# A change to a kernel

A Trainium2 kernel in raw Bass. Each change is traced through the code before it is run; then its result is given, and at the end why.

## The inputs

The reference program's inputs, by name, type and shape:

~~~text
dense_ctx: float32 [2048, 16]
ids: int32 [2048, 39]
tbl_0: float32 [12500, 16]
tbl_1: float32 [1250, 16]
tbl_2: float32 [1250, 16]
tbl_3: float32 [125000, 16]
tbl_4: float32 [1000, 16]
tbl_5: float32 [125000, 16]
tbl_6: float32 [12500, 16]
tbl_7: float32 [1250, 16]
tbl_8: float32 [1250, 16]
tbl_9: float32 [12500, 16]
tbl_10: float32 [12500, 16]
tbl_11: float32 [12500, 16]
tbl_12: float32 [1000, 16]
tbl_13: float32 [1000, 16]
tbl_14: float32 [1000, 16]
tbl_15: float32 [1250, 16]
tbl_16: float32 [125000, 16]
tbl_17: float32 [1250, 16]
tbl_18: float32 [1000, 16]
tbl_19: float32 [1250, 16]
tbl_20: float32 [1250, 16]
tbl_21: float32 [1250, 16]
tbl_22: float32 [12500, 16]
tbl_23: float32 [125000, 16]
tbl_24: float32 [12500, 16]
tbl_25: float32 [1000, 16]
tbl_26: float32 [1000, 16]
tbl_27: float32 [125000, 16]
tbl_28: float32 [12500, 16]
tbl_29: float32 [12500, 16]
tbl_30: float32 [1250, 16]
tbl_31: float32 [1250, 16]
tbl_32: float32 [125000, 16]
tbl_33: float32 [1000, 16]
tbl_34: float32 [125000, 16]
tbl_35: float32 [1000, 16]
tbl_36: float32 [12500, 16]
tbl_37: float32 [125000, 16]
tbl_38: float32 [1000, 16]
W_top1: float32 [208, 512]
b_top1: float32 [512]
W_top2: float32 [512, 256]
b_top2: float32 [256]
W_top3: float32 [256, 1]
L0_rec_W0: float32 [128, 1521]
L0_rec_b0: float32 [128]
L0_rec_W1: float32 [128, 2496]
L0_rec_b1: float32 [128]
~~~

## The kernel

This version passes the check below. Lines that stand in the diff are not repeated here, as marked.

~~~python
import concourse.bass as bass
from concourse import mybir
from contextlib import ExitStack
B, F, D = 2048, 39, 16
H1, L0, L1 = 64, 128, 128
DENSE, N1, N2 = 16, 512, 256
BT = 128
NBT = B // BT
TD = 4
COLS = TD * BT
TPB = D // TD
TILES = NBT * TPB
GROUPS, PER_GROUP, PARTS = 4, 10, 3
EXTRA = 128 - 3 * F
C0 = 6
# ... lines 16 to 29 stand in the diff
    gained = {s: 0 for s in chosen}
    for h in range(F):
        if h not in gained:
            s = min((x for x in out[h] if x in gained), key=lambda x: gained[x])
            out[h].remove(s)
            out[s].append(h)
            gained[s] += 1
    slots = 3 * C0
    chosen.sort(key=lambda s: -len(out[s]))
    left = [p % F for p in range(3 * F)] + chosen
    chunks = []
    for c in range(C0):
        rows = [out[p % F][3 * c + p // F] for p in range(3 * F)]
        rows += [out[s][slots + c] for s in chosen if slots + c < len(out[s])]
        chunks.append(rows)
    assert len({frozenset((left[p], m)) for rows in chunks for p, m in enumerate(rows)}) == F * (F - 1) // 2
    return left, chunks
def schedule():
    steps = [(0, 0, i) for i in range(C0 // 2)]
    for t in range(TILES):
        here = LAST_STEPS if t == TILES - 1 else STEPS
        steps += [(t + 1 - layer, layer, i) for layer, i in here]
    return steps
def layer1_chunks(i):
    g = 2 * (i % 2)
    return [(g, i // 2), (g + 1, i // 2)]
def dlrm_cin_program(nc, dense_t, ids, tables, w0_a, w0_b, b0, w1, b1, wt1, bt1, wt2, bt2, wt3,
                     sel_pairs, sel_left, sel_layer1, identity, out):
    f32, f32r, bf16, i32 = mybir.dt.float32, mybir.dt.float32r, mybir.dt.bfloat16, mybir.dt.int32
    ALU, ACT = mybir.AluOpType, mybir.ActivationFunctionType
    left, chunks0 = layer0_pairs()
    rows0 = [len(rows) for rows in chunks0]
    order = schedule()
    number = {s: n for n, s in enumerate(order)}
    split_steps = [n for n, (_, layer, i) in enumerate(order) if (layer, i) in SPLIT]
    plain_steps = [n for n, (_, layer, i) in enumerate(order) if (layer, i) not in SPLIT]
    split_rank = {n: k for k, n in enumerate(split_steps)}
# ... lines 67 to 72 stand in the diff
            return value
        assert value > 0
        return bt * per + (value - per)
    def wait(eng, sem, value):
        if not isinstance(value, int) or value > 0:
            eng.wait_ge(sem, value)
    ctx = ExitStack()
    with ctx:
        def sb(name, shape, dt):
            return ctx.enter_context(nc.sbuf_tensor(name, shape, dt))
        def sem(name):
            return ctx.enter_context(nc.semaphore(name))
        ident = sb("ident", [128, 128], bf16)
        sel0 = sb("sel0", [128, C0, 128], bf16)
# ... lines 87 to 96 stand in the diff
        bias1 = sb("bias1", [128, 1], f32)
        top1a = sb("top1a", [128, N1], f32)
        top1b = sb("top1b", [128, N1], f32)
        biast1 = sb("biast1", [128, N1 // 128], f32)
        top2 = sb("top2", [128, N1 // 128, N2], f32)
        biast2 = sb("biast2", [128, N2 // 128], f32)
        top3 = sb("top3", [128, N2 // 128], f32)
        idx = [sb(f"idx{k}", [128, F], i32) for k in range(2)]
        rows = [sb(f"rows{k}", [128, GROUPS * PER_GROUP, D], f32) for k in range(2)]
        one = sb("one", [128, 1], f32)
        settled = sb("settled", [1, 1], f32)
        rest1 = sb("rest1", [128, TD, GROUPS, PER_GROUP], f32)
        rest2 = sb("rest2", [128, TD, GROUPS, PER_GROUP], f32)
        parts = sb("parts", [128, TPB, TD, 128], bf16)
        ep = sb("ep", [128, TPB, COLS], bf16)
        left_e = sb("left_e", [128, NLEFT, COLS], f32)
        squares = sb("squares", [F, NLEFT, COLS], f32)
        y2 = sb("y2", [128, TPB, COLS], f32)
        relu0 = sb("relu0", [128, TPB, COLS], f32)
        relu1 = sb("relu1", [128, TPB, COLS], f32)
        z = sb("z", [128, NZ, 2, COLS], f32)
# ... lines 118 to 138 stand in the diff
        folded = sem("folded")
        w_high = sem("w_high")
        w_ready = sem("w_ready")
        pool_did = sem("pool_did")
        parts_made = sem("parts_made")
        tr_done = sem("tr_done")
        ep_made = sem("ep_made")
        lrep_done = sem("lrep_done")
        left_made = sem("left_made")
        rep_done = sem("rep_done")
# ... lines 149 to 154 stand in the diff
        y2_made = sem("y2_made")
        acc1_read = sem("acc1_read")
        relu_read = [sem(f"relu_read{k}") for k in range(2)]
        feat_made = sem("feat_made")
        h1_done = sem("h1_done")
        h1_made = sem("h1_made")
        h2_done = sem("h2_done")
        h2_made = sem("h2_made")
        s_done = sem("s_done")
        s_made = sem("s_made")
# ... lines 165 to 171 stand in the diff
                sp.dma_start(idx[k][:, :], ids[k * BT:(k + 1) * BT, :]).then_inc(idx_in[k], 16)
            for tile, src in ((ident[:, :], identity), (sel0[:, :, :], sel_pairs), (sela[:, :], sel_left),
                              (sel1[:, :, :], sel_layer1), (bias0[:, :], b0), (bias1[:, :], b1)):
                sp.dma_start(tile, src).then_inc(consts_in, 16)
# ... lines 176 to 181 stand in the diff
                sp.dma_start(tile, src).then_inc(mlp_in, 16)
            with sp.Fori(1, NBT // 2) as pair:
# ... lines 184 to 198 stand in the diff
            per_pair = [0]
            def link(ins):
                links[0] += 1
                ins.then_inc(pool_did, 1)
            def linked(pair):
                if isinstance(pair, int):
                    wait(pool, pool_did, links[0])
                else:
                    pool.wait_ge(pool_did, pair * per_pair[0] + (links[0] - per_pair[0]))
            def settle(pair):
                linked(pair)
                link(nc.gpsimd.tensor_tensor(settled[:, :], one[0:1, :], one[0:1, :], ALU.add))
# ... lines 211 to 286 stand in the diff
                        iteration(pair, k, q)
            nc.gpsimd.memset(one[:, :], 1.0)
            nc.gpsimd.memset(parts[:, :, :, :], 0.0)
            for k in range(2):
                nc.gpsimd.memset(rows[k][:, F:, :], 0.0)
            nc.gpsimd.memset(top1b[:, :], 0.0)
# ... lines 293 to 313 stand in the diff
            with eng.Fori(1, NBT - 1) as bt:
                for q in range(TPB):
                    body(bt, q)
            for q in range(TPB):
                body(NBT - 1, q)
        @block.tensor
# ... lines 320 to 333 stand in the diff
                t, layer, i = order[n]
                wait(pe, z_made, count(bt, n - 1, STEPS_B) if n >= 2 else 0)
                if layer == 0:
                    for c in range(2):
                        last = nc.tensor.matmul(rep[n % 2][:, c, :], sel0[:, 2 * i + c, :], ep[:, t % TPB, :],
                                                start=True, stop=True)
                else:
                    for c, (g, r) in enumerate(layer1_chunks(i)):
                        at = slice(32 * g, 32 * g + PARTS * PER_GROUP)
                        last = nc.tensor.matmul(rep[n % 2][:, c, :], sel1[at, r, :], ep[at, t % TPB, :],
                                                start=True, stop=True)
                last.then_inc(rep_done, 1)
            def products(bt, n):
                t, layer, i = order[n]
                acc = acc1 if layer else acc0
                first, final = i == 0, i == (C1 if layer else C0) // 2 - 1
                if first:
                    wait(pe, acc1_read if layer else acc0_read, count(bt, t, TPB) if t else 0)
                if first and not layer:
# ... lines 353 to 359 stand in the diff
                    if layer:
                        g, r = layer1_chunks(i)[c]
                        chunk = C1 // GROUPS * g + r
                        k = H1 if chunk == C1 - 1 else 128
                        whole, high, low = w1s, w1h, w1l
                    else:
                        chunk, k = 2 * i + c, rows0[2 * i + c]
                        whole, high, low = w0s, w0h, w0l
                    start, stop = first and layer == 1 and c == 0, final and c == 1
                    if n in split_rank:
                        s = split_rank[n] % NZH
                        nc.tensor.matmul(acc, low[0:k, chunk, :], zh[0:k, s, c, :], start=start, stop=False)
                        nc.tensor.matmul(acc, high[0:k, chunk, :], zl[0:k, s, c, :], start=False, stop=False)
                        last = nc.tensor.matmul(acc, high[0:k, chunk, :], zh[0:k, s, c, :],
                                                start=False, stop=stop)
                    else:
                        last = nc.tensor.matmul(acc, whole[0:k, chunk, :],
                                                zp[0:k, plain_rank[n] % NZP, c, :], start=start, stop=stop)
                last.then_inc(w_done, 1)
            def iteration(bt, q):
                t = TPB * (bt if isinstance(bt, int) else 1) + q
                here = LAST_STEPS if t == TILES - 1 else STEPS
                n0 = number[(t + 1 - here[0][0], *here[0])]
                for p in range(len(here)):
                    replicate(bt, n0 + p)
                    if n0 + p >= LAG:
                        products(bt, n0 + p - LAG)
                    if p == P_T and t + 2 < TILES:
# ... lines 388 to 393 stand in the diff
                replicate_left(0, t)
            pe.wait_ge(w_ready, 1)
            for n in range(C0 // 2):
                replicate(0, n)
# ... lines 398 to 436 stand in the diff
                k = split_rank[n]
                act.wait_ge(z_made, count(bt, n + 1, STEPS_B))
                if k >= NZH:
                    act.wait_ge(w_done, count(bt, split_steps[k - NZH] + 1, STEPS_B))
                nc.scalar.activation(zh[:, k % NZH, :, :], z[:, k % NZ, :, :], ACT.Copy).then_inc(zh_made, 1)
            def parts_out(bt, t):
                act.wait_ge(tr_done, count(bt, t + 1, TPB))
                if t >= TPB:
                    act.wait_ge(rep_done, count(bt, number[(t - TPB, 1, C1 // 2 - 1)] + 1, STEPS_B))
                nc.scalar.activation(ep[:, t % TPB, :], tr, ACT.Copy).then_inc(ep_made, 1)
            def left_out(bt, t):
                act.wait_ge(lrep_done, count(bt, t + 1, TPB))
                if t >= NLEFT:
                    act.wait_ge(w_done, count(bt, number[(t - NLEFT, 0, C0 // 2 - 1)] + 1, STEPS_B))
                nc.scalar.activation(left_e[:, t % NLEFT, :], lrep, ACT.Copy)
                nc.scalar.activation(squares[:, t % NLEFT, :], lrep[0:F, :], ACT.Square).then_inc(left_made, 1)
            def layer0_out(bt, t):
                act.wait_ge(w_done, count(bt, number[(t, 0, C0 // 2 - 1)] + 1, STEPS_B))
                if t >= TPB:
# ... lines 456 to 461 stand in the diff
                    .then_inc(acc0_read, 1)
                act.wait_ge(y2_half, count(bt, t + 1, TPB))
                nc.scalar.activation(y2[H1:128, s, :], y2[0:H1, s, :], ACT.Copy).then_inc(y2_made, 1)
            def layer1_out(bt, t):
                act.wait_ge(w_done, count(bt, number[(t, 1, C1 // 2 - 1)] + 1, STEPS_B))
                if t >= TPB:
                    act.wait_ge(relu_read[1], count(bt, (t - TPB) // 2 + 1, 2))
                nc.scalar.activation(relu1[:, t % TPB, :], acc1, ACT.Relu, bias=bias1[:, :])\
                    .then_inc(acc1_read, 1)
            def iteration(bt, q):
                t = TPB * (bt if isinstance(bt, int) else 1) + q
                here = LAST_STEPS if t == TILES - 1 else STEPS
                n0 = number[(t + 1 - here[0][0], *here[0])]
                for p, step in enumerate(here):
                    if t == 0 and step == (1, 0):
                        layer0_out(0, 0)
                    if step in SPLIT:
                        high_part(bt, n0 + p)
                    if p == P_E and t + 2 < TILES:
                        parts_out(bt, t + 2)
                    if p == P_Y1 and t > 0:
                        layer1_out(bt, t - 1)
                    if p == P_Y0 and t + 1 < TILES:
# ... lines 485 to 490 stand in the diff
            act.wait_ge(consts_in, 16 * CONSTS)
            for t in range(2):
                parts_out(0, t)
                left_out(0, t)
            for n in range(C0 // 2):
                if n in split_rank:
# ... lines 497 to 510 stand in the diff
                t, layer, i = order[n]
                dve.wait_ge(rep_done, count(bt, n + 1, STEPS_B))
                if i == 0:
                    dve.wait_ge(y2_made if layer else left_made, count(bt, t + 1, TPB))
# ... lines 515 to 521 stand in the diff
                    if k >= NZP:
                        dve.wait_ge(w_done, count(bt, plain_steps[k - NZP] + 1, STEPS_B))
                    to = zp[:, k % NZP, :, :]
# ... lines 525 to 530 stand in the diff
                    dve.wait_ge(w_done, count(bt, split_steps[k - NZH] + 1, STEPS_B))
                nc.vector.tensor_tensor(zl[:, k % NZH, :, :], z[:, k % NZ, :, :],
                                        zh[:, k % NZH, :, :].bitcast(f32), ALU.subtract).then_inc(zl_made, 1)
            def iteration(bt, q):
                t = TPB * (bt if isinstance(bt, int) else 1) + q
                here = LAST_STEPS if t == TILES - 1 else STEPS
# ... lines 537 to 544 stand in the diff
            nc.vector.tensor_tensor(w0l[:, :, :], w0s[:, 0:C0, :], w0h[:, :, :].bitcast(f32), ALU.subtract)
            nc.vector.tensor_tensor(w1l[:, :, :], w1s[:, :, :], w1h[:, :, :].bitcast(f32), ALU.subtract)\
# ... lines 547 to 568 stand in the diff
    from concourse.bass_utils import run_bass_kernel_spmd
    bf16 = np.dtype("bfloat16")
    left, chunks0 = layer0_pairs()
    def part_row(f, n):
        return 32 * (f // PER_GROUP) + n * PER_GROUP + f % PER_GROUP
    sel_pairs = np.zeros((128, C0, 128), bf16)
    sel_left = np.zeros((128, 128), bf16)
    sel_layer1 = np.zeros((128, C1 // GROUPS, 128), bf16)
    for n in range(PARTS):
        for c, rows in enumerate(chunks0):
            for p, m in enumerate(rows):
                sel_pairs[part_row(m, n), c, p] = 1
        for p, h in enumerate(left):
            sel_left[part_row(h, n), p] = 1
        for m in range(F):
            j = m % PER_GROUP
            sel_layer1[part_row(m, n), j // 2, (j % 2) * H1:(j % 2 + 1) * H1] = 1
    w0 = np.asarray(inputs["L0_rec_W0"])
    w0_a = np.zeros((128, C0 + 1, L0), w0.dtype)
    w0_b = np.zeros((128, C0, L0), w0.dtype)
    for c, rows in enumerate(chunks0):
        for p, m in enumerate(rows):
            w0_a[p, c, :] = w0[:, left[p] * F + m]
            w0_b[p, c, :] = w0[:, m * F + left[p]]
    for m in range(F):
        w0_a[m, C0, :] = w0[:, m * F + m]
    w1 = np.asarray(inputs["L0_rec_W1"])
    rows1 = w1.reshape(L1, H1, F).transpose(2, 1, 0)
    w1_c = np.zeros((C1, 2, H1, L1), w1.dtype)
    w1_c.reshape(2 * C1, H1, L1)[0:F] = rows1
    w1_c = w1_c.reshape(C1, 128, L1).transpose(1, 0, 2)
    arrays = {
        "dense_t": np.asarray(inputs["dense_ctx"]).T,
        "ids": np.asarray(inputs["ids"]),
        **{f"tbl_{f}": np.asarray(inputs[f"tbl_{f}"]) for f in range(F)},
        "w0_a": w0_a, "w0_b": w0_b, "b0": np.asarray(inputs["L0_rec_b0"]).reshape(L0, 1),
        "w1": w1_c, "b1": np.asarray(inputs["L0_rec_b1"]).reshape(L1, 1),
        "wt1": np.asarray(inputs["W_top1"]), "bt1": np.asarray(inputs["b_top1"]).reshape(N1 // 128, 128).T,
        "wt2": np.asarray(inputs["W_top2"]), "bt2": np.asarray(inputs["b_top2"]).reshape(N2 // 128, 128).T,
        "wt3": np.asarray(inputs["W_top3"]).reshape(N2 // 128, 128).T,
        "sel_pairs": sel_pairs, "sel_left": sel_left, "sel_layer1": sel_layer1,
        "identity": np.eye(128, dtype=np.float32).astype(bf16),
    }
    arrays = {n: np.ascontiguousarray(a) for n, a in arrays.items()}
    nc = bacc.Bacc("TRN2", target_bir_lowering=False, num_devices=1)
    ap = {n: nc.dram_tensor(n, a.shape, mybir.dt.from_np(a.dtype), kind="ExternalInput").ap()
          for n, a in arrays.items()}
    out = nc.dram_tensor("scores", (B, 1), mybir.dt.float32, kind="ExternalOutput").ap()
    dlrm_cin_program(nc, ap["dense_t"], ap["ids"], [ap[f"tbl_{f}"] for f in range(F)], ap["w0_a"], ap["w0_b"],
                     ap["b0"], ap["w1"], ap["b1"], ap["wt1"], ap["bt1"], ap["wt2"], ap["bt2"], ap["wt3"],
                     ap["sel_pairs"], ap["sel_left"], ap["sel_layer1"], ap["identity"], out)
    r = run_bass_kernel_spmd(nc, [arrays], core_ids=[0])
    return r.results[0]["scores"]
~~~

## The check

Each version is built for the chip and then run in the instruction-level simulator with its race detector on. The run must end, and the outputs must be finite and agree with the reference within bounds. A version can fail by a data race, a semaphore race, a deadlock, NaN or inf, wrong values, a read of memory that it has not written, or a refusal by the build. The simulator fills memory that was never written with NaN and refuses most reads of bytes that still belong to an earlier tile.

## Change 1, to the kernel above

~~~diff
--- before.py
+++ after.py
@@ -16,14 +16,20 @@
 C1 = 20
 STEPS = [(0, i) for i in range(C0 // 2)] + [(1, i) for i in range(C1 // 2)]
 LAST_STEPS = STEPS[C0 // 2:]
-SPLIT = {(0, 0), (0, 2), (1, 0), (1, 1), (1, 3), (1, 4), (1, 6), (1, 7), (1, 9)}
-LAG = 4
+PLAIN = {(0, 1)}
+SPLIT = set(STEPS) - PLAIN
+POOLED = {(1, 1), (1, 4), (1, 7)}
+LAG = 5
 SUB_LAG = 2
-NZ, NZH, NZP = 4, 6, 4
+NZ, NZH, NZP = 4, 8, 2
 NLEFT = 2
 P_T, P_A = 2, 8
-P_E, P_Y1, P_Y0, P_AE = 3, 5, 8, 9
-GATHERS = [13, 13, 13, 0]
+P_E, P_Y1, P_Y0, P_AE = 3, LAG + 1, LAG + 4, 10
+P_SUM = LAG + 2
+MLP_AT = [(2, 2), (2, 8), (3, 3)]
+MLP_OUT_AT = [(2, 4), (2, 11), (3, 5)]
+GATHERS = [10, 10, 10, 9]
+assert sum(GATHERS) == F and max(GATHERS) <= len(STEPS)
 def layer0_pairs():
     out = {h: [(h + s) % F for s in range(1, (F + 1) // 2)] for h in range(F)}
     chosen = [k * F // EXTRA for k in range(EXTRA)]
@@ -67,6 +73,9 @@
     plain_rank = {n: k for k, n in enumerate(plain_steps)}
     STEPS_B = TPB * len(STEPS)
     SPLITS_B = TPB * len(SPLIT)
+    POOLED_B = TPB * len(POOLED)
+    low_rank = {n: sum((order[m][1:] in POOLED) == (order[n][1:] in POOLED) for m in split_steps[:k])
+                for k, n in enumerate(split_steps)}
     assert SPLITS_B % NZ == 0 and SPLITS_B % NZH == 0 and (STEPS_B - SPLITS_B) % NZP == 0 and STEPS_B % 2 == 0
     def count(bt, value, per):
         if isinstance(bt, int):
@@ -87,10 +96,8 @@
         sela = sb("sela", [128, 128], bf16)
         sel1 = sb("sel1", [128, C1 // GROUPS, 128], bf16)
         w0s = sb("w0s", [128, C0 + 1, L0], f32)
-        w0q = sb("w0q", [128, C0, L0], f32)
         w0h = sb("w0h", [128, C0, L0], f32r)
         w0l = sb("w0l", [128, C0, L0], f32r)
-        w1s = sb("w1s", [128, C1, L1], f32)
         w1h = sb("w1h", [128, C1, L1], f32r)
         w1l = sb("w1l", [128, C1, L1], f32r)
         bias0 = sb("bias0", [128, 1], f32)
@@ -118,21 +125,24 @@
         zh = sb("zh", [128, NZH, 2, COLS], f32r)
         zl = sb("zl", [128, NZH, 2, COLS], f32r)
         zp = sb("zp", [128, NZP, 2, COLS], f32)
+        stage = z[:, :, :, :].rearrange("p s c n -> p (s c n)")
+        w1s = stage[:, 0:C1 * L1].rearrange("p (c o) -> p c o", o=L1)
+        w0q = stage[:, C1 * L1:(C1 + C0) * L1].rearrange("p (c o) -> p c o", o=L0)
         suma = [sb(f"suma{k}", [128, COLS], f32) for k in range(2)]
         sumb = [sb(f"sumb{k}", [128, COLS], f32) for k in range(2)]
-        feat_a = sb("feat_a", [128, B], f32)
-        feat_b = sb("feat_b", [128, B], f32)
-        assert NZ == N1 // 128 and NZP >= 4 and N2 // 128 == 2
-        hid1 = z[:, :, :, :].rearrange("p (a b) c n -> p a (b c) n", a=2)
-        hid2 = zp[:, 0:2, :, :]
-        score = zp[0:1, 2:4, :, :].rearrange("p a b n -> p (a b n)")
+        feat_a = sb("feat_a", [128, BT], f32)
+        feat_b = sb("feat_b", [128, BT], f32)
+        hid1 = sb("hid1", [128, N1 // 128, BT], f32)
+        hid2 = sb("hid2", [128, N2 // 128, BT], f32)
+        score = sb("score", [1, B], f32)
         ps = ctx.enter_context(nc.psum_tensor("ps", [128, 8, 512], f32))
         rep = [ps[:, 0:2, :], ps[:, 2:4, :]]
-        acc0, acc1, tr, lrep = ps[:, 4, :], ps[:, 5, :], ps[:, 6, :], ps[:, 7, :]
+        acc0, acc1, mlp = ps[:, 4, :], ps[:, 5, :], ps[:, 7, :]
+        tr = lrep = ps[:, 6, :]
         consts_in = sem("consts_in")
         w_in = sem("w_in")
         mlp_in = sem("mlp_in")
-        dense_in = [sem(f"dense_in{k}") for k in range(B // 512)]
+        dense_in = sem("dense_in")
         idx_in = [sem(f"idx_in{k}") for k in range(2)]
         gathered = [sem(f"gathered{k}") for k in range(2)]
         zeroed = sem("zeroed")
@@ -149,6 +159,7 @@
         z_made = sem("z_made")
         zh_made = sem("zh_made")
         zl_made = sem("zl_made")
+        zl_pool = sem("zl_pool")
         w_done = sem("w_done")
         y2_half = sem("y2_half")
         acc0_read = sem("acc0_read")
@@ -165,7 +176,8 @@
         stored = sem("stored")
         block = ctx.enter_context(nc.Block())
         CONSTS, WEIGHTS, MLPS = 6, 3, 7
-        NBLK = B // 512
+        def low_done(n):
+            return (zl_pool, POOLED_B) if order[n][1:] in POOLED else (zl_made, SPLITS_B - POOLED_B)
         @block.sync
         def _(sp):
             for k in range(2):
@@ -176,6 +188,7 @@
             for tile, src in ((w0s[:, :, :], w0_a), (w0q[:, :, :], w0_b), (w1s[:, :, :], w1)):
                 sp.dma_start(tile, src).then_inc(w_in, 16)
             sp.wait_ge(zeroed, 1)
+            sp.dma_start(relu0[0:DENSE, 0, 0:BT], dense_t[:, 0:BT]).then_inc(dense_in, 16)
             for tile, src in ((top1a[:, :], wt1[H1:H1 + L1, :]), (top1b[H1:128, :], wt1[0:H1, :]),
                               (top1b[0:DENSE, :], wt1[H1 + L1:, :]), (biast1[:, :], bt1), (top2[:, :, :], wt2.rearrange("(k p) n -> p k n", p=128)),
                               (biast2[:, :], bt2), (top3[:, :], wt3)):
@@ -184,15 +197,9 @@
                 for k in range(2):
                     sp.wait_ge(gathered[k], pair * (16 * F))
                     sp.dma_start(idx[k][:, :], ids[bass.ds((pair * 2 + k) * BT, BT), :]).then_inc(idx_in[k], 16)
-            for blk in range(NBLK):
-                cols = slice(blk * 512, (blk + 1) * 512)
-                sp.wait_ge(feat_made, 2 * (blk + 1) * (512 // BT))
-                sp.dma_start(feat_b[0:DENSE, cols], dense_t[:, cols]).then_inc(dense_in[blk], 16)
-            for blk in range(NBLK):
-                sp.wait_ge(s_made, blk + 1)
-                sp.dma_start(out[blk * 512:(blk + 1) * 512, :].rearrange("n o -> o n"),
-                             score[0:1, blk * 512:(blk + 1) * 512]).then_inc(stored, 16)
-            sp.wait_ge(stored, 16 * NBLK)
+            sp.wait_ge(s_made, NBT)
+            sp.dma_start(out.rearrange("n o -> o n"), score[:, :]).then_inc(stored, 16)
+            sp.wait_ge(stored, 16)
         @block.gpsimd
         def _(pool):
             links = [0]
@@ -211,76 +218,96 @@
             def rounded(to, of):
                 return nc.gpsimd.tensor_tensor(to, of, one[:, :].unsqueeze(2).unsqueeze(3).to_broadcast(
                     [128, TD, GROUPS, PER_GROUP]), ALU.mult)
-            def lookup(pair, k, first, n):
-                settle(pair)
-                for f in range(first, first + n):
-                    pool.indirect_dma_start(rows[k][:, f, :], None, tables[f],
-                                            bass.IndirectOffsetOnAxis(ap=idx[k][:, f:f + 1], axis=0))\
-                        .then_inc(gathered[k], 16)
-            def split(pair, k, q):
+            def lookup(k, f):
+                pool.indirect_dma_start(rows[k][:, f, :], None, tables[f],
+                                        bass.IndirectOffsetOnAxis(ap=idx[k][:, f:f + 1], axis=0))\
+                    .then_inc(gathered[k], 16)
+            def split(pair, k, q, part):
                 src = rows[k][:, :, q * TD:(q + 1) * TD].rearrange("p (g j) d -> p d g j", g=GROUPS)
                 to = [parts[:, q, :, :].rearrange("p d (g r) -> p d g r", g=GROUPS)
                       [:, :, :, n * PER_GROUP:(n + 1) * PER_GROUP] for n in range(PARTS)]
-                link(rounded(to[0], src))
+                if part == 0:
+                    link(rounded(to[0], src))
+                    return
                 linked(pair)
-                link(nc.gpsimd.tensor_tensor(rest1[:, :, :, :], src, to[0], ALU.subtract))
-                linked(pair)
-                link(rounded(to[1], rest1[:, :, :, :]))
-                linked(pair)
-                link(nc.gpsimd.tensor_tensor(rest2[:, :, :, :], rest1[:, :, :, :], to[1], ALU.subtract))
-                linked(pair)
-                rounded(to[2], rest2[:, :, :, :]).then_inc(parts_made, 1)
+                if part == 1:
+                    link(nc.gpsimd.tensor_tensor(rest1[:, :, :, :], src, to[0], ALU.subtract))
+                if part == 2:
+                    link(rounded(to[1], rest1[:, :, :, :]))
+                if part == 3:
+                    link(nc.gpsimd.tensor_tensor(rest2[:, :, :, :], rest1[:, :, :, :], to[1], ALU.subtract))
+                if part == 4:
+                    rounded(to[2], rest2[:, :, :, :]).then_inc(parts_made, 1)
             relus = [relu0, relu1]
             feats = [feat_b, feat_a]
             def sum_first():
                 for l in range(2):
                     nc.gpsimd.tensor_tensor(suma[l][:, :], relus[l][:, 0, :], relus[l][:, 1, :], ALU.add)\
                         .then_inc(relu_read[l], 1)
-            def sum_rest(pair, bt):
-                wait(pool, feat_made, bt * 2)
-                for l in range(2):
-                    nc.gpsimd.tensor_tensor(sumb[l][:, :], relus[l][:, 2, :], relus[l][:, 3, :], ALU.add)\
-                        .then_inc(relu_read[l], 1)
-                for l in range(2):
-                    pool.wait_ge(relu_read[l], bt * 2 + 2)
-                    link(nc.gpsimd.tensor_tensor(suma[l][:, :], suma[l][:, :], sumb[l][:, :], ALU.add))
-                linked(pair)
-                for l in range(2):
-                    link(nc.gpsimd.tensor_tensor(sumb[l][:, 0:2 * BT], suma[l][:, 0:2 * BT],
-                                                 suma[l][:, 2 * BT:4 * BT], ALU.add))
-                linked(pair)
-                for l in range(2):
-                    nc.gpsimd.tensor_tensor(feats[l][:, bass.ds(bt * BT, BT)], sumb[l][:, 0:BT],
-                                            sumb[l][:, BT:2 * BT], ALU.add).then_inc(feat_made, 1)
+            def sum_rest(pair, bt, part):
+                if part == 0:
+                    wait(pool, feat_made, bt * 2)
+                    for l in range(2):
+                        nc.gpsimd.tensor_tensor(sumb[l][:, :], relus[l][:, 2, :], relus[l][:, 3, :], ALU.add)\
+                            .then_inc(relu_read[l], 1)
+                if part == 1:
+                    for l in range(2):
+                        pool.wait_ge(relu_read[l], bt * 2 + 2)
+                        link(nc.gpsimd.tensor_tensor(suma[l][:, :], suma[l][:, :], sumb[l][:, :], ALU.add))
+                if part == 2:
+                    linked(pair)
+                    for l in range(2):
+                        link(nc.gpsimd.tensor_tensor(sumb[l][:, 0:2 * BT], suma[l][:, 0:2 * BT],
+                                                     suma[l][:, 2 * BT:4 * BT], ALU.add))
+                if part == 3:
+                    linked(pair)
+                    for l in range(2):
+                        nc.gpsimd.tensor_tensor(feats[l][:, :], sumb[l][:, 0:BT], sumb[l][:, BT:2 * BT],
+                                                ALU.add).then_inc(feat_made, 1)
             def iteration(pair, k, q):
                 whole = isinstance(pair, int)
                 bt = pair * 2 + k
                 bt0 = bt if whole else 2 + k
                 t0 = TPB * bt0 + q
                 def c(value, per_btile):
+                    assert whole or value > 0
                     return value if whole else pair * (2 * per_btile) + (value - 2 * per_btile)
-                if not whole or bt + 2 < NBT:
-                    if q == 0:
-                        pool.wait_ge(idx_in[k], c(16 * (bt0 // 2 + 2), 8))
-                        pool.wait_ge(parts_made, c(TPB * (bt0 + 1), TPB))
-                    if GATHERS[q]:
-                        lookup(pair, k, sum(GATHERS[:q]), GATHERS[q])
-                if not whole or t0 + TPB < TILES:
-                    o = 1 - k
-                    if q == 0:
-                        pool.wait_ge(gathered[o], c(16 * F * ((bt0 + 1) // 2 + 1), 8 * F))
-                    pool.wait_ge(tr_done, c(t0 + 1, TPB))
-                    split(pair, o, q)
-                if q == 0 and bt0 > 0:
-                    pool.wait_ge(acc1_read, c(t0, TPB))
-                    pool.wait_ge(acc0_read, c(t0, TPB))
-                    sum_rest(pair, bt - 1)
-                if q == 2:
-                    pool.wait_ge(acc1_read, c(t0, TPB))
-                    pool.wait_ge(acc0_read, c(t0, TPB))
-                    if bt0 > 0:
-                        linked(pair)
-                    sum_first()
+                here = LAST_STEPS if t0 == TILES - 1 else STEPS
+                n0 = number[(t0 + 1 - here[0][0], *here[0])]
+                for p in range(len(here)):
+                    n = n0 + p - SUB_LAG
+                    if order[n][1:] in POOLED:
+                        r = split_rank[n]
+                        pool.wait_ge(zh_made, c(r + 1, SPLITS_B))
+                        if r >= NZH:
+                            pool.wait_ge(w_done, c(split_steps[r - NZH] + 1, STEPS_B))
+                        nc.gpsimd.tensor_tensor(zl[:, r % NZH, :, :], z[:, r % NZ, :, :],
+                                                zh[:, r % NZH, :, :].bitcast(f32), ALU.subtract)\
+                            .then_inc(zl_pool, 1)
+                    if p < GATHERS[q] and (not whole or bt + 2 < NBT):
+                        if q == 0 and p == 0:
+                            pool.wait_ge(idx_in[k], c(16 * (bt0 // 2 + 2), 8))
+                            pool.wait_ge(parts_made, c(TPB * (bt0 + 1), TPB))
+                            settle(pair)
+                        lookup(k, sum(GATHERS[:q]) + p)
+                    if p % 2 and p < 10 and (not whole or t0 + TPB < TILES):
+                        if p == 1:
+                            if q == 0:
+                                pool.wait_ge(gathered[1 - k], c(16 * F * ((bt0 + 1) // 2 + 1), 8 * F))
+                            pool.wait_ge(tr_done, c(t0 + 1, TPB))
+                        split(pair, 1 - k, q, p // 2)
+                    if q == 0 and bt0 > 0 and 0 <= p - P_SUM < 4:
+                        if p == P_SUM:
+                            pool.wait_ge(acc1_read, c(t0, TPB))
+                            pool.wait_ge(acc0_read, c(t0, TPB))
+                        sum_rest(pair, bt - 1, p - P_SUM)
+                    if q == 2 and p == P_SUM:
+                        pool.wait_ge(acc1_read, c(t0, TPB))
+                        pool.wait_ge(acc0_read, c(t0, TPB))
+                        pool.wait_ge(dense_in, c(16 * (bt0 + 1), 16))
+                        if bt0 > 0:
+                            linked(pair)
+                        sum_first()
             def both(pair):
                 for k in range(2):
                     for q in range(TPB):
@@ -293,21 +320,25 @@
             nc.gpsimd.memset(relu0[:, :, :], 0.0).then_inc(zeroed, 1)
             pool.wait_ge(zeroed, 1)
             pool.wait_ge(idx_in[0], 16)
-            lookup(0, 0, 0, F)
+            for f in range(F):
+                lookup(0, f)
             pool.wait_ge(gathered[0], 16 * F)
             for q in range(TPB):
-                split(0, 0, q)
+                for part in range(5):
+                    split(0, 0, q, part)
             pool.wait_ge(idx_in[1], 16)
-            lookup(0, 1, 0, F)
+            for f in range(F):
+                lookup(1, f)
             both(0)
-            per_pair[0] = 2 * (TPB * 4 + 4 + sum(n > 0 for n in GATHERS))
+            per_pair[0] = 2 * (TPB * 4 + 4 + 1)
             with pool.Fori(1, NBT // 2 - 1) as pair:
                 both(pair)
             links[0] += per_pair[0] * (NBT // 2 - 3)
             both(NBT // 2 - 1)
             pool.wait_ge(acc1_read, TILES)
             pool.wait_ge(acc0_read, TILES)
-            sum_rest(NBT // 2 - 1, NBT - 1)
+            for part in range(4):
+                sum_rest(NBT // 2 - 1, NBT - 1, part)
         def iterations(eng, body):
             for q in range(TPB):
                 body(0, q)
@@ -320,14 +351,13 @@
         def _(pe):
             def transpose_parts(bt, t):
                 pe.wait_ge(parts_made, count(bt, t + 1, TPB))
-                wait(pe, ep_made, count(bt, t, TPB) if t else 0)
+                wait(pe, left_made, count(bt, t, TPB) if t else 0)
                 for d in range(TD):
                     last = nc.tensor.matmul(tr[:, d * BT:(d + 1) * BT], parts[:, t % TPB, d, :], ident[:, :],
                                             start=True, stop=True)
                 last.then_inc(tr_done, 1)
             def replicate_left(bt, t):
                 pe.wait_ge(ep_made, count(bt, t + 1, TPB))
-                wait(pe, left_made, count(bt, t, TPB) if t else 0)
                 nc.tensor.matmul(lrep, sela[:, :], ep[:, t % TPB, :], start=True, stop=True)\
                     .then_inc(lrep_done, 1)
             def replicate(bt, n):
@@ -353,7 +383,8 @@
                     pe.wait_ge(left_made, count(bt, t + 1, TPB))
                     nc.tensor.matmul(acc, w0s[0:F, C0, :], squares[:, t % NLEFT, :], start=True, stop=False)
                 if n in split_rank:
-                    pe.wait_ge(zl_made, count(bt, split_rank[n] + 1, SPLITS_B))
+                    low, per = low_done(n)
+                    pe.wait_ge(low, count(bt, low_rank[n] + 1, per))
                 else:
                     pe.wait_ge(z_made, count(bt, n + 1, STEPS_B))
                 for c in range(2):
@@ -388,6 +419,32 @@
                         transpose_parts(bt, t + 2)
                     if p == P_A and t + 2 < TILES:
                         replicate_left(bt, t + 2)
+                    if (q, p) in MLP_AT and t >= TPB:
+                        mlp_layer(bt, MLP_AT.index((q, p)))
+            def mlp_layer(bt, layer):
+                b0 = bt if isinstance(bt, int) else 1
+                if layer == 0:
+                    pe.wait_ge(mlp_in, 16 * MLPS)
+                    pe.wait_ge(feat_made, count(bt, 2 * b0, 2))
+                    for m in range(N1 // 128):
+                        ms = slice(m * 128, (m + 1) * 128)
+                        nc.tensor.matmul(mlp[:, ms], top1b[:, ms], feat_b[:, :], start=True, stop=False)
+                        last = nc.tensor.matmul(mlp[:, ms], top1a[:, ms], feat_a[:, :], start=False, stop=True)
+                    last.then_inc(h1_done, 1)
+                if layer == 1:
+                    pe.wait_ge(h1_made, count(bt, b0, 1))
+                    for m in range(N2 // 128):
+                        ms = slice(m * 128, (m + 1) * 128)
+                        for k in range(N1 // 128):
+                            last = nc.tensor.matmul(mlp[:, ms], top2[:, k, ms], hid1[:, k, :],
+                                                    start=k == 0, stop=k == N1 // 128 - 1)
+                    last.then_inc(h2_done, 1)
+                if layer == 2:
+                    pe.wait_ge(h2_made, count(bt, b0, 1))
+                    for k in range(N2 // 128):
+                        last = nc.tensor.matmul(mlp[0:1, 0:BT], top3[:, k:k + 1], hid2[:, k, :],
+                                                start=k == 0, stop=k == N2 // 128 - 1)
+                    last.then_inc(s_done, 1)
             pe.wait_ge(consts_in, 16 * CONSTS)
             for t in range(2):
                 transpose_parts(0, t)
@@ -398,39 +455,8 @@
             iterations(pe, iteration)
             for n in range(len(order) - LAG, len(order)):
                 products(0, n)
-            pe.wait_ge(mlp_in, 16 * MLPS)
-            def mlp1(blk):
-                cols = slice(blk * 512, (blk + 1) * 512)
-                pe.wait_ge(feat_made, 2 * (blk + 1) * (512 // BT))
-                pe.wait_ge(dense_in[blk], 16)
-                for m in range(N1 // 128):
-                    wait(pe, h1_made, (blk - 1) * (N1 // 128) + m + 1)
-                    ms = slice(m * 128, (m + 1) * 128)
-                    nc.tensor.matmul(ps[:, m, :], top1a[:, ms], feat_a[:, cols], start=True, stop=False)
-                    nc.tensor.matmul(ps[:, m, :], top1b[:, ms], feat_b[:, cols], start=False, stop=True)\
-                        .then_inc(h1_done, 1)
-            def mlp2(blk):
-                pe.wait_ge(h1_made, (blk + 1) * (N1 // 128))
-                for m in range(N2 // 128):
-                    wait(pe, h2_made, (blk - 1) * (N2 // 128) + m + 1)
-                    for k in range(N1 // 128):
-                        last = nc.tensor.matmul(ps[:, 4 + m, :], top2[:, k, m * 128:(m + 1) * 128],
-                                                hid1[:, blk % 2, k, :], start=k == 0, stop=k == N1 // 128 - 1)
-                    last.then_inc(h2_done, 1)
-            def mlp3(blk):
-                pe.wait_ge(h2_made, (blk + 1) * (N2 // 128))
-                wait(pe, s_made, blk)
-                for k in range(N2 // 128):
-                    last = nc.tensor.matmul(ps[0:1, 6, :], top3[:, k:k + 1], hid2[:, blk % 2, k, :],
-                                            start=k == 0, stop=k == N2 // 128 - 1)
-                last.then_inc(s_done, 1)
-            pe.wait_ge(acc1_read, TILES)
-            mlp1(0)
-            for blk in range(NBLK):
-                if blk + 1 < NBLK:
-                    mlp1(blk + 1)
-                mlp2(blk)
-                mlp3(blk)
+            for layer in range(3):
+                mlp_layer(NBT, layer)
         @block.scalar
         def _(act):
             def high_part(bt, n):
@@ -456,6 +482,9 @@
                     act.wait_ge(z_made, count(bt, number[(t - TPB, 1, C1 // 2 - 1)] + 1, STEPS_B))
                     act.wait_ge(relu_read[0], count(bt, (t - TPB) // 2 + 1, 2))
                 s = t % TPB
+                if s == 0 and t:
+                    cols = bass.ds((bt + 1) * BT, BT)
+                    act.dma_start(relu0[0:DENSE, 0, 0:BT], dense_t[:, cols]).then_inc(dense_in, 16)
                 nc.scalar.activation(y2[0:H1, s, :], acc0[0:H1, :], ACT.Relu, bias=bias0[0:H1, :])\
                     .then_inc(y2_half, 1)
                 nc.scalar.activation(relu0[H1:128, s, :], acc0[H1:128, :], ACT.Relu, bias=bias0[H1:128, :])\
@@ -485,6 +514,21 @@
                         layer0_out(bt, t + 1)
                     if p == P_AE and t + 2 < TILES:
                         left_out(bt, t + 2)
+                    if (q, p) in MLP_OUT_AT and t >= TPB:
+                        mlp_out(bt, MLP_OUT_AT.index((q, p)))
+            def mlp_out(bt, layer):
+                b0 = bt if isinstance(bt, int) else 1
+                done, made, hid, bias, n = [(h1_done, h1_made, hid1, biast1, N1 // 128),
+                                            (h2_done, h2_made, hid2, biast2, N2 // 128),
+                                            (s_done, s_made, None, None, 0)][layer]
+                act.wait_ge(done, count(bt, b0, 1))
+                for m in range(n):
+                    last = nc.scalar.activation(hid[:, m, :], mlp[:, m * 128:(m + 1) * 128], ACT.Relu,
+                                                bias=bias[:, m:m + 1])
+                if layer == 2:
+                    last = nc.scalar.activation(score[:, bass.ds((bt - 1) * BT, BT)], mlp[0:1, 0:BT], ACT.Copy)
+                last.then_inc(made, 1)
+            act.wait_ge(mlp_in, 16 * MLPS)
             act.wait_ge(folded, 1)
             nc.scalar.activation(w0h[:, :, :], w0s[:, 0:C0, :], ACT.Copy)
             nc.scalar.activation(w1h[:, :, :], w1s[:, :, :], ACT.Copy).then_inc(w_high, 1)
@@ -497,14 +541,8 @@
                     high_part(0, n)
             iterations(act, iteration)
             layer1_out(NBT - 1, TILES - 1)
-            act.wait_ge(mlp_in, 16 * MLPS)
-            for blk in range(NBLK):
-                for m in range(N1 // 128):
-                    act.wait_ge(h1_done, blk * (N1 // 128) + m + 1)
-                    if blk >= 2:
-                        act.wait_ge(h2_done, (blk - 1) * (N2 // 128))
-                    nc.scalar.activation(hid1[:, blk % 2, m, :], ps[:, m, :], ACT.Relu,
-                                         bias=biast1[:, m:m + 1]).then_inc(h1_made, 1)
+            for layer in range(3):
+                mlp_out(NBT, layer)
         @block.vector
         def _(dve):
             def pair_products(bt, n):
@@ -515,7 +553,8 @@
                 if n in split_rank:
                     k = split_rank[n]
                     if k >= NZ:
-                        dve.wait_ge(zl_made, count(bt, k - NZ + 1, SPLITS_B))
+                        low, per = low_done(split_steps[k - NZ])
+                        dve.wait_ge(low, count(bt, low_rank[split_steps[k - NZ]] + 1, per))
                     to = z[:, k % NZ, :, :]
                 else:
                     k = plain_rank[n]
@@ -525,6 +564,8 @@
                 factor = (y2[:, t % TPB, :] if layer else left_e[:, t % NLEFT, :]).unsqueeze(1).to_broadcast([128, 2, COLS])
                 nc.vector.tensor_tensor(to, rep[n % 2], factor, ALU.mult).then_inc(z_made, 1)
             def low_part(bt, n):
+                if n not in split_rank or order[n][1:] in POOLED:
+                    return
                 k = split_rank[n]
                 dve.wait_ge(zh_made, count(bt, k + 1, SPLITS_B))
                 if k >= NZH:
@@ -537,8 +578,7 @@
                 n0 = number[(t + 1 - here[0][0], *here[0])]
                 for n in range(n0, n0 + len(here)):
                     pair_products(bt, n)
-                    if n - SUB_LAG in split_rank:
-                        low_part(bt, n - SUB_LAG)
+                    low_part(bt, n - SUB_LAG)
             dve.wait_ge(w_in, 16 * WEIGHTS)
             nc.vector.tensor_tensor(w0s[:, 0:C0, :], w0s[:, 0:C0, :], w0q[:, :, :], ALU.add).then_inc(folded, 1)
             dve.wait_ge(w_high, 1)
@@ -547,22 +587,10 @@
                 .then_inc(w_ready, 1)
             for n in range(C0 // 2):
                 pair_products(0, n)
-                if n - SUB_LAG in split_rank:
-                    low_part(0, n - SUB_LAG)
+                low_part(0, n - SUB_LAG)
             iterations(dve, iteration)
             for n in range(len(order) - SUB_LAG, len(order)):
-                if n in split_rank:
-                    low_part(NBT - 1, n)
-            dve.wait_ge(mlp_in, 16 * MLPS)
-            for blk in range(NBLK):
-                for m in range(N2 // 128):
-                    dve.wait_ge(h2_done, blk * (N2 // 128) + m + 1)
-                    if blk >= 2:
-                        dve.wait_ge(s_done, blk - 1)
-                    nc.vector.tensor_scalar(hid2[:, blk % 2, m, :], ps[:, 4 + m, :], biast2[:, m:m + 1], 0.0,
-                                            ALU.add, ALU.max).then_inc(h2_made, 1)
-                dve.wait_ge(s_done, blk + 1)
-                nc.vector.tensor_copy(score[0:1, blk * 512:(blk + 1) * 512], ps[0:1, 6, :]).then_inc(s_made, 1)
+                low_part(NBT - 1, n)
 def kernel(**inputs):
     import numpy as np
     import concourse.bacc as bacc
~~~

### Trace

1. Hunks in order.
 - Constants: `PLAIN = {(0, 1)}`, all other steps split; `POOLED` steps (1,1), (1,4), (1,7); LAG 5; NZ, NZH, NZP = 4, 8, 2; new P_ positions; GATHERS 10, 10, 10, 9.
 - `low_rank`, `POOLED_B`: counters per low-part engine.
 - SBUF: `w1s` and `w0q` become views of `z`; `feat_a`, `feat_b` shrink to 128 columns; `hid1`, `hid2`, `score` get storage.
 - PSUM: `tr` and `lrep` share bank 6; `mlp` takes bank 7.
 - Semaphores: one `dense_in`, a new `zl_pool`.
 - SP: first dense load into `relu0`, one final store.
 - Pool: gathers, splits and sums interleaved with pooled subtracts.
 - PE, ACT: MLP per batch tile inside the loop; ACT loads later dense slices.
 - DVE: pooled low parts skipped, MLP work removed.

2. Divisibility and space. 12 splits per tile give SPLITS_B = 48, divisible by 4 and 8; plain 4 is divisible by 2; STEPS_B = 52 is even. SBUF changes per partition: −13312 (weights), −15360 (feats), +16384 (`zh`, `zl`), −8192 (`zp`), +11264 (hid, score), so usage falls.

3. Does the view of `z` hold weights while products overwrite them? The view needs 26·128 = 3328 elements of 4096. Readers are the DVE fold, the ACT copy into `w1h` (`w_high`) and the DVE subtract into `w1l`, which increments `w_ready`. PE has `pe.wait_ge(w_ready, 1)` before the first `replicate`, and DVE waits `rep_done` before writing `z`. Later `whole = w1s` is bound, but every layer-1 step is split, so it is never read. Layer 0's plain step reads `w0s`, still separate.

4. Low parts. `low_done(n)` picks `zl_pool` (12 per batch tile) or `zl_made` (36). Each engine increments in step order, so rank+1 names the exact subtract. For t=0, (1,1) is n=7, and Pool reaches it at p=6. In the last tile n0=822, p runs 0 to 9, n ends at 829, which is (1,7); the remaining 830 and 831 are DVE's tail. DVE reuses a `z` slot after the low part four splits back, which follows `zh_made`, so both readers are done. `zl` reuse on Pool waits `w_done` of `split_steps[r - NZH]`. In the register loop 96 ranks per pair keep the slots aligned. A negative `n - SUB_LAG` returns at `n not in split_rank`.

5. Does LAG 5 deadlock at the start? ACT's `layer0_out(0,0)` at (1,0) waits `w_done` ≥ 3, so products(2), which PE issues at p=4 after replicate(7). That needs `z_made` ≥ 6, steps 0 to 5, none of which needs `y2`. Their split ranks are 0 to 3, so no slot wait. low(2) is issued by DVE after step 4, and its high part belongs to ACT's prologue. DVE blocks for `y2_made` only at step 6. The chain ends.

6. Middle trip. Pool at p=7, q=0 waits `acc1_read` ≥ t0. ACT's layer1_out(t0−1) at p=6 needs PE products at p=4, with low part n0−1 made at DVE p=1. ACT through p=6 needs `z` through n0+6, whose slot was freed by low(n0+2) on DVE. The pooled n0+4 was issued at Pool p=6, before the blocking wait. No cycle.

7. Bank 6. `transpose_parts(t+2)` waits `left_made` ≥ t+2, the end of the previous `lrep` reads; `replicate_left` waits `ep_made` ≥ t+3, the end of the `tr` read. ACT's copy precedes the square in its FIFO. Alternation is complete.

8. Bank 7. Layers 1 and 2 wait `h1_made`, `h2_made`. Layer 0 of the next batch tile has no wait on `s_made`; can it overwrite the unread score? It waits `feat_made` ≥ 2·bt. That follows Pool's `acc1_read` ≥ 4bt, incremented by ACT's layer1_out in iteration 4bt, p=6, while the score copy was ACT work in iteration 4bt−1, p=5. The Trainium skill's tensor engine page gives ScalarE a strict FIFO, so the copy precedes it. The tail, 32 after `acc1_read` ≥ 64, follows the copy in iteration 63. Groups within the bank run one after another, so a later start clears bits only of finished groups.

9. Single-buffered feats. sum_rest writes them at q=0, p=10, and PE reads at q=2, p=2. The next overwrite follows `acc1_read` of later tiles, which follows `w_done` from later matmuls. The Trainium skill's tensor engine page states that matmuls complete in program order, so the reads are finished.

10. Dense rows. `relu0` is zeroed, then SP loads slot 0, columns 0:128, after `zeroed`. Sums over slots and four column blocks add only zeros, leaving dense in rows 0 to 15, matching `top1b`. ACT's load for bt+1 is in `layer0_out` with t=4(bt+1), after `relu_read[0]` ≥ 2bt+1, exactly the sum_first that read the old slice. Pool waits 16(bt+1) before reading; for pair=1, k=0 that is 48. Each load follows the consumption of its predecessor, so no two loads share the count in flight. The maximum column is 15·128+128 = 2048.

11. Pool links. Per batch tile 16 from splits, 4 from sums, 1 from settle: 21, so 42 per pair matches `per_pair`. The loop runs pairs 1 to 6, traced once plus five. Split part 4 and sum part 2 share p=9 without shared scratch; `rest1`, `rest2` keep `linked` between write and read, and `suma`, `sumb` keep `linked` or the `relu_read` wait. Gathers at q>0 have no new settle, but q=0 already waited `idx_in` and `parts_made` ≥ 4(bt+1), which covers every read of `rows[k]`.

12. MLP waits. ACT (2,4) needs PE (2,2); PE (2,8) needs ACT (2,4); ACT (2,11) needs PE (2,8); PE (3,3) and ACT (3,5) follow. Counts are bt for each semaphore, 16 at the tail. ACT waits `mlp_in` first; SP's loads depend only on Pool memsets. The store waits `s_made` ≥ 16.

13. Operands. Pool's new subtract reads SBUF `z` and `zh` as f32 and writes `zl` in f32r; GpSimd touches no PSUM. The Trainium skill does not say whether GpSimd rounds to f32r as VectorE does, a small residual risk. `mlp` is read by ACT only.

14. Forecast: no fault was met. The riskiest new access is the layer 0 overwrite of bank 7, closed by `pe.wait_ge(feat_made, count(bt, 2 * b0, 2))` through `acc1_read`. The version should pass.

Verdict before the run: it passes the check (chance of passing: 82 in 100).

### Result

The version deadlocked.

~~~text
DeadlockException: Deadlock detected!
simulate(): machine quiescent with 5 timeline(s) still parked — deadlock:
  Core 0: DVE waits for PE, PE waits for ACT, ACT waits for DVE.
  The program has branches, so an instruction said to be still to come may never run.
  Core 0: DVE is stuck at I-5491 (EventSemaphore, just before kernel.py:565): rep_done (Sem118) is 828 and must be >= 829. PE I-3490 (Matmult, kernel.py:373) would add 1, but comes 8 instructions after I-3481, where PE is stuck; 3 more instructions would add to it.
  Core 0: PE is stuck at I-3481 (EventSemaphore, just before kernel.py:402): acc1_read (Sem127) is 62 and must be >= 63. ACT I-4368 (Activation, kernel.py:498) would add 1, but comes 3 instructions after I-4364, where ACT is stuck; 1 more instruction would add to it.
  Core 0: ACT is stuck at I-4364 (EventSemaphore, just before kernel.py:467): z_made (Sem119) is 828 and must be >= 829. DVE I-5492 (TensorTensor, kernel.py:565) would add 1, but comes 1 instruction after I-5491, where DVE is stuck; 3 more instructions would add to it.
  Core 0: SP is stuck at I-102 (DMACopy, kernel.py:201): s_made (Sem136) is 15 and must be >= 16. ACT I-4390 (Activation, kernel.py:529) would add 1, but comes 18 instructions after I-4364, where ACT is stuck.
  Core 0: PL is stuck at I-1622 (EventSemaphore, just before kernel.py:284): zh_made (Sem120) is 764 and must be >= 766. ACT I-4365 (Activation, kernel.py:467) would add 1, but comes 1 instruction after I-4364, where ACT is stuck; 3 more instructions would add to it.
~~~

## Trying a fix

DVE needs `rep_done` 829, from `replicate` of step 828. PE waits before that for `acc1_read` 63. ACT would supply it, but waits for `z_made` 829, DVE's product of step 828. Pool and SP only wait behind this ring. In the last tile `here` is `LAST_STEPS`, so `n0` is 822 and its first step opens `acc1`. With `LAG` 5, PE meets `products(822)` at p=5, before `replicate(828)` at p=6. ACT's `layer1_out` for tile 62 stands at `P_Y1`, p=6, behind `high_part(828)`. The change set this off with `LAG + 1` and by making (1, 6)'s neighbourhood fully split: formerly p=5 held the unsplit (1, 5). A repair can place `layer1_out` before the high part at p=6. `P_Y1 = LAG` does so for every tile and keeps both lag and splits. `P_Y0` is unused in the last tile.

~~~diff
--- before.py
+++ after.py
@@ -25,5 +25,5 @@
 NLEFT = 2
 P_T, P_A = 2, 8
-P_E, P_Y1, P_Y0, P_AE = 3, LAG + 1, LAG + 4, 10
+P_E, P_Y1, P_Y0, P_AE = 3, LAG, LAG + 4, 10
 P_SUM = LAG + 2
 MLP_AT = [(2, 2), (2, 8), (3, 3)]
~~~

At p=5 ACT needs `high_part(827)`, whose replication precedes PE's blocked wait, and `w_done` 822 from PE's p=4. Then `acc1_read` reaches 63 and the tail can drain. In ordinary tiles the same p=4 products need only low parts made earlier, and Pool's sums at p=7 still follow. No count or space changes. The remaining risk is a fault in the tail or in the values, such as Pool's `f32r` output, that the deadlock hid. Chance of passing: 85 in 100.

The patched version passed the check.

The run confirms that `P_Y1 = LAG` removes the deadlock and that no second fault hid behind it; the patched version was not run on a chip. The patch cures the fault. In every tile it gives up one step of slack before ACT waits for the last layer-1 products. Calling `layer1_out` ahead of `if step in SPLIT:` would also serve. The try blames "(1, 6)'s neighbourhood", but (1, 6) was already in `SPLIT`: `LAG + 1` at 6 suffices.

## Why change 1 failed

In the tile that opens with layer 1, ACT must free `acc1` before any high part whose replication PE issues after the blocked products. Before the change `layer1_out` also came one trip after those products, but its trip held the unsplit (1,5), so no high part stood before it. A chip would hang too: the waits are circular in each engine's program order, and the Trainium skill's hangs page names unsatisfiable waits as a cause (chip not run).

The trace in hindsight. Step 6 holds for the trip it names, but it stopped there. It ran a middle trip, found "No cycle", and no later step repeated the walk for the last tile. Step 4 did reach the last tile, with n0=822, but only for Pool's and DVE's low parts; step 5 tested deadlock only at the start. No step asked which wait PE meets at p = 5 there.

The printed `STEPS[C0 // 2:]` shifts (1,0) from position 3 to 0, while `P_Y1` stays at 6. Computing 822 + 5 − 5 = 822 shows that PE opens `acc1` at p = 5, before `replicate(828)`, and reading `if step in SPLIT:` ahead of `if p == P_Y1` in ACT's loop shows the rest. The patched version changes only that position.

Step 14's "no fault was met" rested on that omission.

To carry over. When a pipelining lag or the set of steps that need an extra engine's work changes, run each engine's issue order by hand in the shortened last iteration, where fixed positions no longer line up with the shifted steps.
